# A change to a kernel

A Trainium2 kernel in raw Bass. Each change is traced through the code before it is run; then its result is given, and at the end why.

## The kernel

This version passes the check below. Parts that the changes do not touch are left out, as marked.

~~~python
from contextlib import ExitStack
import numpy as np
import concourse.bass as bass
from concourse import mybir
F32 = mybir.dt.float32
BF16 = mybir.dt.bfloat16
U32 = mybir.dt.uint32
ALU = mybir.AluOpType
ACT = mybir.ActivationFunctionType
AX = mybir.AxisListType.X
P = 128
NB = 32
# ... lines 13 to 23 left out
NH, DH = 4, 32
CH = 32
NP = NH * GB
# ... lines 27 to 31 left out
a_y/0 s_a a_ga/0 a_s0/0 a_km/0 s_m a_y/1 a_kt/0 a_err/0 a_s0/1 a_ga/1 a_km/1 a_dots/0 a_y/2 a_kt/1 s_x a_err/1 a_c/0
a_s0/2 c_v/0 a_dots/1 a_y/3 c_v/1 c_v/2 a_s1/0 a_out/0 a_ga/2 a_c/1 c_v/3 a_ga/3 a_km/2 a_y/6 a_s0/3 a_s1/1 a_y/7
a_out/1 a_km/3 a_kt/2 a_ga/6 a_kt/3 a_na/0 a_err/2 x_tr/0 a_na/1 a_dots/2 a_s0/6 a_km/6 x_v/0 a_ga/7 a_err/3 x_q/0
x_tr/1 a_s0/7 a_load/0 x_sc/0 a_kt/6 a_c/2 s_f a_dots/3 x_q/1 x_v/1 a_s1/2 x_ex/0 a_out/2 x_sc/1 a_km/7 a_c/3 x_pT/0
x_ex/1 x_pv/0 a_na/2 a_err/6 s_b1 x_pT/1 x_na/0 a_s1/3 s_w x_pv/1 x_hF/0 x_tr/2 s_b2 c_q/0 a_dots/6 a_kt/7 x_q/2 x_na/1
c_sc/0 c_ex/0 x_sc/2 a_err/7 a_out/3 x_hF/1 c_pT/0 x_ex/2 c_pv/0 c_q/1 a_c/6 a_na/3 c_sc/1 c_na/0 x_v/2 a_dots/7 s_y
s_g1 c_hF/0 x_pT/2 x_tr/3 c_w1/0 c_ex/1 a_s1/6 x_pv/2 x_q/3 x_na/2 c_ft/0 a_c/7 x_v/3 s_g2 a_out/6 x_sc/3 c_fa/0 x_hF/2
c_pT/1 a_s1/7 x_ex/3 s_g3 c_q/2 c_pv/1 a_na/6 a_out/7 c_sc/2 c_nb/0 x_pT/3 c_v/6 f_tr/0 c_na/1 s_g4 x_pv/3 f_lg/0 c_ex/2
x_tr/6 c_hF/1 f_lt/0 f_mu/0 x_na/3 f_hid.0-4/0 f_cnt/0 a_na/7 x_hF/3 x_q/6 f_hid.5/0 f_gl/0 x_tr/7 c_w1/1 c_q/3 x_sc/6
c_pT/2 c_sc/3 x_ex/6 c_ft/1 c_pv/2 f_gw/0 x_q/7 f_e.0-1/0 c_ex/3 f_e.2/0 x_sc/7 f_d.0/0 c_fa/1 f_d.1/0 x_pT/6 x_v/6
c_na/2 f_d.2/0 f_e.3/0 c_pT/3 x_ex/7 f_e.4-5/0 x_pv/6 c_pv/3 c_nb/1 f_d.3-5/0 f_tr/1 c_hF/2 f_lg/1 x_na/6 f_out/0 f_lt/1
x_v/7 c_w1/2 f_mu/1 x_pT/7 f_na/0 f_hid.0-1/1 b_tr/0 c_na/3 x_hF/6 x_pv/7 f_cnt/1 b_q/0 f_hid.2/1 f_gl/1 c_ft/2 c_hF/3
c_q/6 f_hid.3/1 b_k/0 x_na/7 b_v/0 f_gw/1 b_ks/0 c_sc/6 x_hF/7 f_hid.4/1 f_e.0/1 b_qs/0 b_vs/0 f_e.1/1 c_fa/2 c_q/7
f_hid.5/1 c_ex/6 f_d.0/1 f_e.2-3/1 f_d.1/1 c_sc/7 c_w1/3 f_e.4/1 c_nb/2 f_e.5/1 f_d.2/1 b_sh/0 c_pT/6 a_load/1 f_d.3/1
c_ft/3 b_ez/0 f_d.4-5/1 c_ex/7 f_tr/2 f_out/1 c_pv/6 b_q2/0 f_lg/2 b_k2/0 f_lt/2 c_pT/7 c_fa/3 b_ss/0 f_mu/2 c_na/6
c_v/7 f_na/1 f_hid.0/2 c_hF/6 f_hid.1/2 b_qn/0 c_pv/7 c_nb/3 c_w1/6 f_hid.2/2 b_tr/1 f_cnt/2 f_tr/3 b_vT/0 b_gg/0 c_ft/6
f_lg/3 f_gl/2 b_k/1 b_q/1 c_na/7 c_fa/6 b_fir/0 b_kk/0 f_lt/3 b_v/1 f_hid.3/2 f_hid.0/3 f_mu/3 c_hF/7 f_hid.4/2 f_gw/2
b_ag/0 f_hid.1/3 c_w1/7 b_sol/0 a_load/2 b_x.0/0 f_e.0/2 b_x.1/0 f_e.1-2/2 b_ks/1 b_x.2/0 f_cnt/3 b_x.3/0 f_e.3/2 b_qs/1
b_x.4/0 c_nb/6 b_q2/1 f_e.4/2 b_x.5/0 f_hid.5/2 f_d.0-1/2 b_k2/1 b_ss/1 b_x.6/0 f_e.5/2 f_d.2-3/2 b_x.7/0 f_d.4/2 f_gl/3
b_vs/1 b_x.8/0 f_d.5/2 f_out/2 b_x.9/0 f_hid.2/3 b_x.10/0 c_ft/7 f_gw/3 b_vT/1 b_x.11/0 c_park/6 f_e.0/3 b_sh/1 b_x.12/0
f_e.1/3 b_x.13-14/0 b_qn/1 b_x.15/0 f_e.2/3 b_x.16/0 f_na/2 b_gg/1 b_x.17-18/0 f_hid.3/3 b_tr/2 b_x.19/0 b_v/2 b_x.20/0
f_hid.4/3 b_x.21/0 b_ez/1 b_vs/2 b_x.22-23/0 b_q/2 b_x.24/0 b_k/2 b_x.25/0 c_fa/7 a_load/3 b_x.26-27/0 b_fir/1 f_d.0/3
f_e.3/3 b_x.28/0 b_kk/1 b_x.29/0 f_e.4/3 b_sh/2 b_x.30/0 f_hid.5/3 b_x.31/0 f_d.1/3 f_e.5/3 b_x.32/0 b_qs/2 f_d.2/3
b_x.33-34/0 b_ez/2 b_ks/2 b_x.35-37/0 f_d.3/3 b_ag/1 b_sol/1 f_d.4/3 b_x.38/0 b_k2/2 b_x.39/0 f_d.5/3 f_out/3
b_x.40-43/0 c_nb/7 b_x.44/0 b_vT/2 b_x.45-51/0 b_x.0/1 b_x.52/0 b_x.1/1 b_q2/2 b_x.53/0 c_park/7 b_ss/2 b_x.2/1 f_na/3
b_x.54-56/0 b_tr/3 b_x.57-60/0 b_x.3/1 b_x.61/0 b_x.4-6/1 b_xo/0 b_qn/2 b_x.7/1 b_gg/2 b_rs/0 b_v/3 b_x.8-12/1 b_q/3
b_xt/0 b_vs/3 b_x.13/1 b_rl/0 b_x.14-16/1 b_k/3 b_qs/3 b_x.17-18/1 b_fir/2 b_u.0/0 b_x.19-20/1 b_kk/2 b_p.0/0 b_ks/3
b_x.21-22/1 b_u.1/0 b_x.23-31/1 b_p.1/0 b_x.32-33/1 b_k2/3 b_q2/3 b_sh/3 b_x.34-41/1 b_ez/3 b_x.42-44/1 b_ss/3
b_x.45-49/1 b_ag/2 b_u.2/0 b_sol/2 b_x.50-51/1 b_qn/3 b_x.52-53/1 b_gg/3 b_x.54-55/1 b_vT/3 b_x.0/2 b_fir/3 b_x.1/2
# ... lines 61 to 69 left out
b_x.55-57/3 b_u.1/2 b_x.58/3 b_lt/0 b_x.59/3 b_o/1 b_x.60/3 b_p.1/2 b_x.61/3 b_xo/3 b_oT/1 b_w/0 b_rs/3 b_mx.0/0 b_oF/1
b_xt/3 b_mx.1/0 b_u.2/2 b_mx.2-3/0 b_rl/3 b_ac/0 b_p.2/2 b_ms/0 b_at/2 b_r.0/1 b_u.3/2 b_u.0/3 b_on/0 b_us/2 y_v/0 y_k/0
b_p.0/3 b_nF/0 b_o/2 b_u.1/3 b_wo/0 a_load/4 b_oT/2 b_p.1/3 b_na/0 b_r.1/1 b_u.2/3 b_oF/2 a_y/4 y_tr/0 b_p.2/3 b_lg/1
b_u.3/3 b_at/3 y_q/0 b_lt/1 a_s0/4 b_w/1 b_mx.0/1 y_sc/0 b_mx.1-2/1 b_us/3 b_mx.3/1 y_ex/0 b_r.0/2 b_ac/1 b_r.1/2 b_o/3
b_lg/2 b_ms/1 a_ga/4 a_km/4 y_pT/0 a_kt/4 b_oT/3 y_k/1 b_on/1 a_err/4 b_lt/2 y_pv/0 b_nF/1 b_oF/3 b_w/2 b_mx.0-1/2
b_wo/1 a_dots/4 b_r.0/3 y_na/0 b_na/1 b_mx.2/2 a_load/5 b_mx.3/2 a_y/5 b_ac/2 b_ms/2 a_c/4 b_r.1/3 y_tr/1 g_tr/0 b_lg/3
a_ga/5 y_q/1 g_b0/0 b_on/2 a_s1/4 g_h.0/0 a_km/5 y_sc/1 b_nF/2 g_lg/0 a_out/4 b_wo/2 a_s0/5 g_d.0/0 a_kt/5 f_load/6
y_ex/1 g_h.1/0 y_v/1 g_h.2/0 a_na/4 a_err/5 y_pT/1 g_h.3/0 b_na/2 y_pv/1 x_tr/4 b_lt/3 a_dots/5 c_v/4 y_k/2 g_d.1/0
b_w/3 y_na/1 x_v/4 g_wd/0 g_h.4/0 y_tr/2 f_tr/6 y_v/2 b_mx.0/3 a_c/5 g_d.2/0 x_q/4 g_b1/0 g_tr/1 b_mx.1/3 y_q/2 x_sc/4
b_mx.2/3 g_h.5/0 a_s1/5 y_sc/2 g_h.0/1 g_d.3/0 b_mx.3/3 y_ex/2 g_b0/1 x_ex/4 a_out/5 g_d.0/1 f_hid.0/6 g_h.1/1 y_pT/2
g_h.2/1 x_pT/4 g_h.3/1 a_na/5 g_b1/1 f_hid.1/6 c_v/5 g_b2/0 g_d.1/1 g_h.6/0 b_ac/3 x_pv/4 g_d.4/0 g_h.4/1 x_na/4 g_d.5/0
g_h.7/0 y_pv/2 x_tr/5 g_b3.0/0 g_h.8/0 x_q/5 b_ms/3 x_hF/4 x_v/5 g_b2/1 y_na/2 g_e1/0 c_q/4 x_sc/5 g_d.2/1 g_b3.0/1
x_ex/5 g_d.6/0 g_e0/0 c_sc/4 g_b3.1/0 g_lg/1 c_ex/4 g_d.7-8/0 g_b4/0 x_pT/5 g_tr/2 b_on/3 g_wd/1 y_k/3 g_h.9/0 c_pT/4
# ... lines 83 to 86 left out
g_b6/1 g_b7/0 g_b3.1/2 g_d.3/2 g_e2/0 f_mu/4 g_wd/2 y_na/3 g_d.6/1 f_hid.0/4 c_fa/5 g_h.9/1 g_b4/2 g_h.4/2 g_tr/3
g_h.5/2 g_e0/2 f_hid.1-2/4 c_nb/5 g_d.7/1 f_cnt/4 f_hid.3/4 g_b0/3 g_b5/2 f_tr/5 f_gl/4 f_hid.2/7 f_hid.4/6 g_lg/3
g_d.8/1 f_hid.4/4 f_lg/5 f_gw/4 g_st/0 g_b7/1 f_lt/5 f_hid.3/7 f_hid.0/5 f_e.0/4 f_hid.1/5 f_e.1/4 f_mu/5 f_hid.2/5
f_hid.4/7 g_b1/3 g_e2/1 f_hid.5/6 g_d.4/2 g_b6/2 g_h.6/2 f_e.2/4 g_b2/3 g_d.9/1 g_h.7/2 g_na/0 f_d.0/4 f_cnt/5 f_d.1/4
f_gl/5 f_e.3/4 g_wd/3 g_d.5/2 f_hid.5/4 g_h.0/3 f_e.4-5/4 f_d.2/4 f_gw/5 g_h.8/2 g_b7/2 f_e.0/5 f_lg/6 g_e3/1 g_e1/2
f_hid.3/5 f_d.3/4 g_st/1 f_d.4/4 f_lt/6 f_d.5/4 f_e.1/5 g_d.6/2 f_out/4 f_e.2/5 g_h.9/2 f_mu/6 g_d.7/2 g_b3.0/3
g_h.1-2/3 f_na/4 f_hid.4/5 g_d.8/2 f_e.3-4/5 b_tr/4 f_d.0/5 g_d.9/2 g_out/0 g_b3.1/3 f_cnt/6 g_e3/2 f_hid.5/5 f_gl/6
b_v/4 f_e.5/5 b_k/4 b_vs/4 f_d.1-2/5 g_na/1 g_b4/3 b_q/4 f_d.3/5 g_d.0/3 f_d.4/5 g_h.3/3 f_gw/6 f_d.5/5 g_b5/3 b_qs/4
g_e2/2 g_d.1/3 g_st/2 b_ks/4 f_e.0-1/6 b_k2/4 g_d.2/3 b_sh/4 f_lg/7 f_out/5 g_h.4/3 f_e.2/6 g_b6/3 f_e.3/6 g_h.5/3
f_d.0/6 g_d.3/3 f_na/5 f_e.4/6 f_lt/7 f_e.5/6 g_d.4-5/3 b_tr/5 f_mu/7 f_d.1-2/6 b_q2/4 g_out/1 g_h.6/3 b_v/5 f_d.3/6
b_vT/4 g_e0/3 f_d.4/6 b_ss/4 b_vs/5 f_d.5/6 b_sh/5 f_out/6 b_ez/4 g_h.7/3 g_d.6/3 g_e1/3 b_qn/4 g_na/2 g_h.8/3 f_cnt/7
b_k/5 g_out/2 b_gg/4 g_h.9/3 f_na/6 f_gl/7 b_ks/5 b_q/5 b_fir/4 g_b7/3 f_gw/7 g_e2/3 b_kk/4 f_e.0-1/7 b_qs/5 g_d.7/3
b_q2/5 b_k2/5 f_e.2-3/7 g_d.8/3 b_ag/4 g_d.9/3 b_tr/6 g_e3/3 b_vT/5 f_e.4/7 g_st/3 b_q/6 b_v/6 b_ss/5 b_sol/4 b_ez/5
b_k/6 b_x.0-1/4 b_vs/6 b_x.2-5/4 b_qn/5 b_ks/6 g_na/3 b_x.6-9/4 b_gg/5 b_x.10-14/4 b_qs/6 b_x.15-17/4 b_fir/5
b_x.18-19/4 b_kk/5 f_d.0/7 b_x.20/4 f_d.1-2/7 b_sh/6 b_x.21-28/4 b_q2/6 b_x.29/4 f_d.3/7 b_ag/5 b_k2/6 b_x.30/4
f_hid.5/7 b_x.31/4 b_ss/6 f_e.5/7 b_x.32-33/4 f_d.4/7 b_x.34/4 b_ez/6 b_x.35/4 b_sol/5 b_x.36-37/4 f_d.5/7 b_x.38/4
f_out/7 b_x.39-42/4 b_x.0/5 b_x.43-44/4 b_x.1/5 b_x.45-46/4 b_x.2/5 b_x.47/4 g_out/3 b_x.3/5 b_x.48/4 b_x.4/5 b_x.49/4
b_qn/6 b_x.50/4 b_vT/6 b_x.5/5 b_x.51/4 b_x.6/5 b_x.52/4 b_x.7/5 b_x.53/4 b_x.8/5 b_x.54/4 f_na/7 b_x.9/5 b_x.55/4
# ... lines 105 to 109 left out
b_x.9/6 b_ez/7 b_x.54/5 b_k2/7 b_x.10/6 b_x.55/5 b_x.11/6 b_x.56/5 b_x.12/6 b_x.57/5 b_x.13/6 b_x.58/5 b_x.14/6 b_x.59/5
b_x.15/6 b_x.60/5 b_ss/7 b_x.16/6 b_x.61/5 b_x.17-18/6 b_qn/7 b_x.19-20/6 b_u.2/4 b_x.21/6 b_xo/5 b_x.22-23/6 b_rs/5
# ... lines 112 to 117 left out
b_x.42-45/7 b_u.1/6 b_x.46/7 b_lt/4 b_x.47-53/7 b_w/4 b_x.54/7 b_r.0/5 b_p.1/6 b_x.55/7 b_mx.0/4 b_x.56/7 b_u.2/6
b_x.57/7 b_mx.1/4 b_x.58/7 b_mx.2/4 b_x.59/7 b_mx.3/4 b_x.60/7 b_p.2/6 b_x.61/7 b_ac/4 b_r.1/5 b_xo/7 b_u.3/6 b_ms/4
b_us/6 b_at/6 b_on/4 b_lg/5 b_rs/7 y_k/4 y_v/4 b_o/6 b_lt/5 b_xt/7 b_nF/4 b_oT/6 b_w/5 b_mx.0/5 b_rl/7 b_wo/4 b_oF/6
b_mx.1/5 b_u.0/7 b_r.0/6 b_na/4 b_p.0/7 b_mx.2-3/5 b_ac/5 b_u.1/7 b_r.1/6 b_ms/5 b_p.1/7 b_u.2/7 b_lg/6 y_tr/4 b_p.2/7
b_lt/6 b_u.3/7 b_at/7 b_us/7 y_q/4 y_k/5 y_sc/4 y_v/5 b_on/5 b_w/6 y_ex/4 b_o/7 b_mx.0/6 b_nF/5 y_pT/4 b_oT/7 b_mx.1/6
b_wo/5 y_pv/4 b_oF/7 b_mx.2-3/6 b_na/5 y_na/4 b_ac/6 b_r.0/7 b_ms/6 b_r.1/7 y_tr/5 g_tr/4 b_on/6 b_lg/7 y_q/5 g_b0/4
b_nF/6 b_lt/7 g_h.0/4 y_sc/5 g_h.1/4 b_w/7 y_ex/5 g_b1/4 b_wo/6 g_d.0/4 g_h.2/4 b_mx.0/7 y_pT/5 g_d.1/4 g_b2/4 b_na/6
g_h.3/4 b_mx.1/7 g_d.2/4 g_h.4/4 y_tr/6 y_pv/5 y_k/6 b_mx.2-3/7 y_q/6 g_d.3-4/4 g_h.5/4 y_na/5 g_b3.0/4 g_h.6/4 g_lg/4
b_ac/7 y_sc/6 b_ms/7 g_tr/5 g_b3.1/4 y_v/6 y_ex/6 g_wd/4 b_on/7 g_b0/5 g_b4/4 g_h.0/5 b_nF/7 y_pT/6 g_h.1/5 g_d.5/4
g_e0/4 b_wo/7 g_b1/5 g_b5/4 g_d.0/5 y_pv/6 y_k/7 g_d.1/5 g_b2/5 g_d.6/4 b_na/7 g_h.2/5 y_na/6 y_tr/7 g_h.3/5 g_tr/6
g_e1/4 y_q/7 g_h.0/6 g_d.2/5 g_lg/5 y_v/7 y_sc/7 g_wd/5 y_ex/7 g_b0/6 g_h.1/6 y_pT/7 g_h.2/6 g_h.7/4 g_h.4/5 y_pv/7
g_b1/6 g_b3.0/5 g_b6/4 g_b3.1/5 g_d.3/5 g_h.5/5 g_d.0/6 y_na/7 g_h.8/4 g_h.3/6 g_tr/7 g_b4/5 g_d.7/4 g_h.0-1/7 g_e0/5
g_b0/7 g_h.2/7 g_d.0/7 g_b2/6 g_h.3/7 g_b5/5 g_b7/4 g_d.1/7 g_b6/5 g_b3.0/6 g_h.6/5 g_h.4/7 g_d.2/7 g_d.1/6 g_b3.1/6
g_b1/7 g_h.5/7 g_h.9/4 g_h.4/6 g_d.4/5 g_h.7/5 g_b2/7 g_d.3/7 g_lg/6 g_d.2/6 g_e2/4 g_h.6/7 g_d.8/4 g_d.5/5 g_wd/6
g_h.5/6 g_b4/6 g_b3.0/7 g_b5/6 g_d.3/6 g_h.8/5 g_d.6/5 g_d.9/4 g_b7/5 g_b3.1/7 g_d.7/5 g_lg/7 g_e1/5 g_b6/6 g_h.9/5
g_h.6/6 g_wd/7 g_e3/4 g_e2/5 g_d.4/6 g_b7/6 g_d.8/5 g_e2/6 g_e0/6 g_h.7/6 g_d.5/6 g_st/4 g_d.9/5 g_b4/7 g_e1/6 g_d.6/6
# ... lines 134 to 172 left out
for _name, _n in (("a_y", 1), ("a_s0", 1), ("a_km", 1), ("a_kt", 1), ("a_ga", 1), ("a_err", 1), ("a_dots", 1), ("a_s1", 1), ("x_tr", 1),
                  ("x_q", 1), ("x_v", 1), ("c_v", 1), ("x_pT", 1), ("x_hF", 1), ("c_q", 1),
                  ("c_pT", 1), ("c_hF", 1), ("c_w1", 1), ("f_tr", 1), ("f_lg", 1), ("f_lt", 1), ("f_gw", 1), ("f_e", 6),
                  ("b_tr", 1), ("b_q", 1), ("b_k", 1), ("b_v", 1), ("b_ss", 1), ("b_vT", 1), ("b_qn", 1),
                  ("b_u", 4), ("b_p", 3), ("b_o", 1), ("b_oT", 1),
                  ("b_oF", 1), ("b_r", 2), ("b_lg", 1), ("b_lt", 1), ("b_mx", 4), ("b_nF", 1), ("b_wo", 1),
# ... lines 179 to 201 left out
    def wait_ge(self, sem, value):
        if value > self.seen.get(sem, 0):
            self.e.wait_ge(sem, value)
            self.seen[sem] = value
    def link(self):
        self.n += 1
        return self.done, 1
    def settle(self):
        self.wait_ge(self.done, self.n)
# ... lines 211 to 227 left out
def hd(ap):
    return ap.rearrange("p (q d) -> p q d", d=DH)
def rep(ap, n):
    return ap.unsqueeze(2).to_broadcast([ap.shape[0], ap.shape[1], n])
def rep_b(ap):
    return ap.unsqueeze(1).to_broadcast([P, GB, ap.shape[1]])
def flat(ap):
    return ap.rearrange("p a b c -> p (a b c)") if len(ap.shape) == 4 else ap.rearrange("p a b -> p (a b)")
# ... lines 236 to 240 left out
def program(nc, ctx, dram, cols, out):
# ... lines 242 to 244 left out
    def sem(name):
        if name not in sems:
            sems[name] = ctx.enter_context(nc.semaphore(name))
        return sems[name]
# ... lines 249 to 252 left out
    def slot(g, i, n=1):
        first = (g % NA * NSLOT + (i + NSLOT // 2 * (g // NA)) % NSLOT) * GT
        return pool[:, first:first + n * GT]
# ... lines 256 to 258 left out
    def rank(steps, below=99):
        at = {}
        for entry in order:
            if entry[0] in steps and entry[1] < below:
# ... lines 263 to 268 left out
    for p_ in ("l0a", "const", "rows", "once_l0", "l0x", "l0f", "l1a", "once_rows", "once_l1", "l1x", "l1f"):
        n_ = sum(width for _, width in cols[p_].values())
# ... lines 271 to 298 left out
    small = {}
    for i_ in range(NA):
# ... lines 301 to 303 left out
        for g_, own, first in ((i_, 0, 40), (i_ + NA, 800, 844)):
# ... lines 305 to 315 left out
            v_.update(carve(tile, 40, ss=(GB, NH), rr=(GB, NH), z=(GB, 8), gg=(NH, GB),
                            padj=(GB, NH), cm=(GB, NH), rq=(GB, NH), wt=(GB, 20), mq=(NP,), ms=(NP,), inverse=(GB, NH)))
# ... lines 318 to 340 left out
    def sync(e):
# ... lines 342 to 419 left out
        def b_ms(g, k):
# ... lines 421 to 428 left out
        steps = dict(c_park=c_park, f_load=f_load, b_sh=b_sh, b_ag=b_ag, b_sol=b_sol, b_xo=b_xo, b_xt=b_xt, b_rs=b_rs, b_rl=b_rl, b_ms=b_ms, g_out=g_out)
# ... lines 430 to 459 left out
        for name, k, g in order:
            if name == "a_load" and g >= NA and g not in EARLY:
                a_load(g, k)
            if name in steps:
                steps[name](g, k)
        for a in range(NA):
            o.wait_ge(sem(f"out{a}"), 16 * (NG // NA))
    def tensor(e):
# ... lines 468 to 551 left out
        def a_y(g, k):
            landed(o, "l0a")
            o.wait_ge(*loaded("xF_in", g))
            f = begin("a_y", g)
# ... lines 556 to 560 left out
        def a_s0(g, k):
            got("a_y", g)
# ... lines 563 to 590 left out
        def a_dots(g, k):
            o.wait_ge(sem("squares"), nth[g])
            f = begin("a_dots", g)
            e.matmul(f.ap[:, 0:3 * GB], ones, flat(small[g]["vec"]), start=True, stop=True).then_inc(f.filled, 1)
# ... lines 595 to 763 left out
        def b_qn(g, k):
            got("b_ss", g)
            f = begin("b_qn", g)
# ... lines 767 to 782 left out
        def by_head(step, g, i):
            heads_f = [begin(step, g, f"h{h}") for h in range(NH)]
            for b in range(GB):
                for h in range(NH):
                    r_ = slice(DH * h, DH * h + DH)
# ... lines 788 to 794 left out
        def b_p(g, k):
# ... lines 796 to 799 left out
            for b in range(GB):
                for h in range(NH):
                    q = h * GB + b
                    m = e.matmul(f.ap[CH * h:CH * h + CH, DH * b:DH * b + DH], kkt[0:CH * c, q, CH * c:CH * c + CH],
                                 hd(slot(g, 14))[0:CH * c, q, :], start=True, stop=True)
            m.then_inc(f.filled, 1)
        def b_u(g, k):
# ... lines 807 to 812 left out
            for b in range(GB):
                for h in range(NH):
                    h_, n = slice(CH * h, CH * h + CH), b * 4 + c
                    m = e.matmul(f.ap[h_, DH * b:DH * b + DH], hd(slot(g, 13))[h_, n, :], hd(slot(g, 12))[h_, c * GB + b, :],
# ... lines 817 to 821 left out
        def b_o(g, k):
# ... lines 823 to 826 left out
            for b in range(GB):
                for h in range(NH):
                    q = h * GB + b
                    m = e.matmul(f.ap[DH * h:DH * h + DH, part(b)], hd(slot(g, 14))[:, q, :], att[:, q, :], start=True, stop=True)
# ... lines 831 to 853 left out
        def b_lt(g, k):
            got("b_lg", g)
            f = begin("b_lt", g)
            e.transpose(f.ap[:, 0:P], slot(g, 15)[:, 0:P], ident).then_inc(f.filled, 1)
        def b_mx(g, k):
            got("b_fir", g, f"h{k}")
            turn(begin("b_mx", g, "s", k), slot(g, 3 + k))
# ... lines 861 to 963 left out
        steps = dict(s_a=s_a, s_x=s_x, s_b1=s_b1, s_w=s_w, s_y=s_y, s_g1=s_g1, s_g2=s_g2, s_g3=s_g3,
                     a_y=a_y, a_s0=a_s0, a_km=a_km, a_kt=a_kt, a_ga=a_ga, a_err=a_err, a_dots=a_dots, a_c=a_c, a_s1=a_s1, a_out=a_out,
# ... lines 966 to 968 left out
                     b_tr=b_tr, b_q=b_q, b_k=b_k, b_v=b_v, b_ss=b_ss, b_vT=b_vT, b_qn=b_qn, b_fir=b_fir, b_kk=b_kk,
                     b_p=b_p, b_u=b_u, b_at=b_at, b_o=b_o, b_oT=b_oT, b_oF=b_oF, b_r=b_r, b_lg=b_lg, b_lt=b_lt, b_mx=b_mx,
# ... lines 971 to 973 left out
        for name, k, g in order:
            if name in steps:
                steps[name](g, k)
    def vector(e):
        o = Own(e, sem("vector_done"))
# ... lines 979 to 999 left out
        def s_a(g, k):
# ... lines 1001 to 1012 left out
            e.tensor_tensor(t_["m0col2"], rate_rows[:, :, :], rep(hb[:, 0:2], GB), ALU.mult).then_inc(*o.link())
            o.settle()
            e.tensor_reduce(rate_bias[:, :], flat(t_["m0col2"]), AX, ALU.add).then_inc(made, 1)
# ... lines 1016 to 1027 left out
        def s_b1(g, k):
# ... lines 1029 to 1031 left out
            e.tensor_copy(flat(taps[:, 1:3, :]), f.ap[:, 0:8]).then_inc(f.emptied, 1)
            e.tensor_copy(taps[:, 0, :], wt("l1a", "q_taps")).then_inc(made, 1)
        def s_w(g, k):
# ... lines 1035 to 1038 left out
            e.tensor_copy(flat(taps_by_row[:, :, :]), f.ap[:, 0:4 * nfg]).then_inc(f.emptied, 1)
# ... lines 1040 to 1155 left out
        def a_c(g, k):
# ... lines 1157 to 1161 left out
            got(fill("a_y", g))
            e.tensor_tensor(y, y, rep(c1, HALF), ALU.mult).then_inc(*o.link())
            o.wait_ge(f.filled, f.n)
            o.settle()
            e.tensor_tensor(t, u, rep(c2, HALF), ALU.mult).then_inc(f.emptied, 1)
# ... lines 1167 to 1219 left out
        def f_lt(g, k):
# ... lines 1221 to 1235 left out
            e.scalar_tensor_tensor(out=flat(lim), in0=flat(lim), scalar=0.2, in1=flat(gap), op0=ALU.mult,
                                   op1=ALU.is_ge).then_inc(*o.link())
            e.tensor_scalar(flat(gap), flat(gap), 0.0, None, ALU.max).then_inc(sem("gap_made"), 1)
# ... lines 1239 to 1245 left out
        def f_mu(g, k):
# ... lines 1247 to 1253 left out
            e.tensor_tensor(flat(gap), flat(gap), flat(lim), ALU.mult).then_inc(*o.link())
# ... lines 1255 to 1257 left out
            e.tensor_reduce(flat(mult), gap.rearrange("p a b c -> p (a b) c"), AX, ALU.add).then_inc(*o.link())
# ... lines 1259 to 1265 left out
            e.tensor_tensor(cs[:, :, 0:3], cs[:, :, 0:3], rep(tot, 3), ALU.is_lt).then_inc(*o.link())
# ... lines 1267 to 1280 left out
            e.tensor_tensor(rw, rw, rep(tot, 8), ALU.mult).then_inc(*o.link())
        def f_cnt(g, k):
# ... lines 1283 to 1296 left out
            e.tensor_tensor(gl, gl, rep(mxe, 9), ALU.subtract).then_inc(sem("logits_made"), 1)
        def f_gl(g, k):
# ... lines 1299 to 1305 left out
            e.tensor_tensor(gl, gl, rep(mxe, 9), ALU.mult).then_inc(*o.link())
# ... lines 1307 to 1309 left out
            e.tensor_tensor(rw, rw, rep(mxe, 8), ALU.mult).then_inc(*o.link())
# ... lines 1311 to 1337 left out
        def b_qn(g, k):
            v, f = small[g], full("b_qn", g)
# ... lines 1340 to 1344 left out
        def b_gg(g, k):
            v = small[g]
            ss, z, gg, padj, cm = (v[n] for n in ("ss", "z", "gg", "padj", "cm"))
# ... lines 1348 to 1353 left out
            e.tensor_scalar(padj, z[:, :, 4:8], 0.09, 0.9, ALU.mult, ALU.add).then_inc(*o.link())
            o.settle()
            e.tensor_tensor(padj, padj, z[:, :, 4:8], ALU.mult).then_inc(*o.link())
            o.settle()
            e.tensor_scalar(cm, padj, -1.0, 1.0, ALU.mult, ALU.add).then_inc(*o.link())
        def b_kk(g, k):
            o.settle()
            for h in range(NH // 2, NH):
                f = full("b_kk", g, f"h{h}")
                e.tensor_tensor(b4(slot(g, 8 + h)), b4(f.ap), rep(small[g]["gg"][:, h, :], P), ALU.mult).then_inc(f.emptied, 1)
# ... lines 1364 to 1368 left out
            tmp = small[g]["sol_t"][:, 0:nm * ni].rearrange("p (m i) -> p m i", m=nm)
            if k == 0 and not second:
                chunked(o, g, "triangles")
                e.tensor_copy(slot(g, 12), wt("const", "unit_rows")).then_inc(*o.link())
                solving[g] = o.n
            o.wait_ge(o.done, solving[g])
            if second:
                m = e.tensor_tensor(x[:, 0:nm, k + 1:], x[:, 0:nm, k + 1:], tmp, ALU.subtract)
                if k == CH - 2:
                    m.then_inc(sem("solved"), 1)
                    return
            else:
                m = e.tensor_tensor(tmp, x[:, 0:nm, k:k + 1].to_broadcast([P, nm, ni]),
                                    a[:, k, k + 1:].unsqueeze(1).to_broadcast([P, nm, ni]), ALU.mult)
            m.then_inc(*o.link())
            solving[g] = o.n
        def b_xo(g, k):
            rhs = slot(g, 14).rearrange("p (h b d) -> p b h d", h=NH, b=GB)
            got(fill("b_vT", g))
            o.wait_ge(sem("key_norm"), g + 1)
            e.tensor_tensor(rhs, slot(g, 2).rearrange("p (b h d) -> p b h d", b=GB, h=NH),
                            small[g]["rr"].unsqueeze(3).to_broadcast([P, GB, NH, DH]), ALU.mult).then_inc(
                sem("rhs_made"), 1)
        def b_p(g, k):
            f, rest = full("b_p", g, "s", k), slot(g, 12)[:, P * (k + 1):P * (k + 2)]
            e.tensor_tensor(rest, rest, f.ap[:, 0:P], ALU.subtract).then_inc(f.emptied, 1)
        def b_u(g, k):
            f, r_ = full("b_u", g, "s", k), slice(CH * k, CH * k + CH)
            for h in range(NH // 2, NH):
                m = e.tensor_copy(slot(g, 14)[r_, part(h)], f.ap[CH * h:CH * h + CH, 0:P])
            m.then_inc(sem("u_halves"), 1)
        def b_at(g, k):
            for h in range(NH):
                f = full("b_at", g, f"h{h}")
                e.tensor_tensor(b4(slot(g, 8 + h)), b4(f.ap), rep_b(up), ALU.mult).then_inc(f.emptied, 1)
        def b_us(g, k):
            f, u = fill("b_u", g, "s", 3), hd(slot(g, 14))
            o.wait_ge(f.emptied, f.n)
            e.tensor_tensor(u, u, rep(flat(small[g]["gg"]), DH), ALU.mult).then_inc(sem("u_scaled"), 1)
        def b_oT(g, k):
            f = full("b_oT", g)
            o.wait_ge(sem("q_norm"), g + 1)
            e.tensor_tensor(hd(slot(g, 13)), hd(f.ap), rep(flat(small[g]["rq"]), DH), ALU.mult).then_inc(f.emptied, 1)
        def b_lt(g, k):
            v, f = small[g], full("b_lt", g)
            w, mq = v["wt"], v["mq"]
            w3, w4 = w.rearrange("p b (h i) -> p (b h) i", i=5), w.rearrange("p b (h i) -> p b h i", i=5)
            e.tensor_tensor(w, f.ap[:, 0:P].rearrange("p (b e) -> p b e", b=GB)[:, :, 0:20], rep_b(wt("rows", "rb2")),
                            ALU.add).then_inc(f.emptied, 1)
            got(f)
            e.tensor_tensor(w4, w4, itau[:, :].unsqueeze(1).unsqueeze(3).to_broadcast([P, GB, NH, 5]), ALU.mult).then_inc(
                *o.link())
            o.settle()
            e.tensor_reduce(mq, w3, AX, ALU.max).then_inc(*o.link())
            o.settle()
            e.tensor_tensor(w3, w3, rep(mq, 5), ALU.subtract).then_inc(sem("mix_made"), 1)
        def b_w(g, k):
            v = small[g]
            w3, mq = v["wt"].rearrange("p b (h i) -> p (b h) i", i=5), v["mq"]
            o.wait_ge(sem("mix_exp"), g + 1)
            e.tensor_reduce(mq, w3, AX, ALU.add).then_inc(*o.link())
            o.settle()
            e.reciprocal(mq, mq).then_inc(*o.link())
            o.settle()
            e.tensor_tensor(mq, mq, flat(v["cm"]), ALU.mult).then_inc(*o.link())
            o.settle()
            e.tensor_tensor(w3, w3, rep(mq, 5), ALU.mult).then_inc(*o.link())
            o.settle()
            e.tensor_tensor(hd(slot(g, 11)), hd(slot(g, 13)), rep(w3[:, :, 4], DH), ALU.mult).then_inc(*o.link())
        def halves(g, i):
            p = slot(g, i, 2).rearrange("p (q f u) -> p q f u", f=4, u=8)
            return p[:, :, 0:2, :], p[:, :, 2:4, :]
        def b_mx(g, k):
            f, shp = full("b_mx", g, "s", k), [P, NP, 4, 8]
            share = small[g]["wt"].rearrange("p b (h i) -> p (b h) i", i=5)[:, :, 0:4].unsqueeze(3).to_broadcast(shp)
            e.tensor_tensor(slot(g, 3 + k).rearrange("p (q f u) -> p q f u", f=4, u=8),
                            f.ap.rearrange("p (q f u) -> p q f u", f=4, u=8), share, ALU.mult).then_inc(f.emptied, 1)
            if k == 3:
                got(f)
                got(fill("b_mx", g, "s", 2))
# ... lines 1449 to 1458 stand in the diff
            o.settle()
            e.tensor_tensor(acc, acc, slot(g, 12), ALU.add).then_inc(sem("o_summed"), 1)
        def b_ms(g, k):
            v = small[g]
            o.wait_ge(sem("o_squared"), g + 1)
            e.tensor_reduce(v["ms"], hd(slot(g, 13)), AX, ALU.add).then_inc(*o.link())
            o.settle()
            e.tensor_scalar(v["ms"], v["ms"], 1.0 / DH, 1e-5, ALU.mult, ALU.add).then_inc(sem("o_square"), 1)
        def b_on(g, k):
            o.wait_ge(sem("o_norm"), g + 1)
            e.tensor_tensor(hd(slot(g, 11)), hd(slot(g, 11)), rep(small[g]["ms"], DH), ALU.mult).then_inc(
                sem("o_scaled"), 1)
        def b_wo(g, k):
            f = full("b_wo", g)
            e.tensor_tensor(slot(g, 0), f.ap, slot(g, 0), ALU.add).then_inc(f.emptied, 1)
            got(f)
            stats("b_wo", g, slot(g, 0))
        def y_v(g, k):
            got(fill("s_y", -1, "bo"))
            f = full("y_v", g)
            e.tensor_tensor(b4(slot(g, 5)), b4(f.ap), rep_b(bo_all[:, :]), ALU.add).then_inc(f.emptied, 1)
        def y_sc(g, k):
            v, f = small[g], full("y_sc", g)
            e.tensor_reduce(v["mx"], b4(f.ap), AX, ALU.min).then_inc(sem("y_max"), 1)
        def y_ex(g, k):
            v = small[g]
            got(fill("y_sc", g))
            e.reciprocal(v["sums"], v["sums"]).then_inc(*o.link())
        def y_pv(g, k):
            f = full("y_pv", g)
            o.settle()
            add_scaled(f, slot(g, 0), slot(g, 0), small[g]["sums"])
            got(f)
            stats("y_pv", g, slot(g, 0))
        def g_b0(g, k):
            got(fill("s_g2", -1, "bce"))
            lg = small[g]["lf"]
            for i, label in enumerate(("low", "high")):
                f, b_ = full("g_b0", g, label), slice(2 * i, 2 * i + 2)
                both = f.ap[:, 0:264].rearrange("p (b t) -> p b t", b=2)
                e.tensor_tensor(lg[:, b_, 0:4], both[:, :, P:], rbias[:, :].unsqueeze(1).to_broadcast([P, 2, 4]), ALU.add)
                e.tensor_tensor(b4(slot(g, 2))[:, b_, :], both[:, :, 0:P], bce[:, :].unsqueeze(1).to_broadcast([P, 2, P]),
                                ALU.add).then_inc(f.emptied, 1)
            got(fill("g_b0", g, "low"))
            got(f)
            stats("g_b0", g, slot(g, 2))
        def g_lg(g, k):
            v, f = small[g], fill("g_b0", g, "high")
            lg, top, wl, we, pr2 = (v[n] for n in ("lf", "top2", "wl", "we", "pr2"))
            e.memset(lg[:, :, 4:8], -BIG).then_inc(*o.link())
            o.settle()
            got(f)
            for b in range(GB):
                m = e.max(top[:, b, :], lg[:, b, :])
            m.then_inc(*o.link())
            o.settle()
            e.tensor_tensor(wl[:, :, 1:2], top[:, :, 1:2], top[:, :, 0:1], ALU.subtract).then_inc(sem("lead_made"), 1)
            for b in range(GB):
                m = e.max_index(v["idx2"][:, b, :], top[:, b, :], lg[:, b, :])
            m.then_inc(*o.link())
            o.settle()
            e.tensor_copy(v["idf2"], v["idx2"][:, :, :]).then_inc(*o.link())
            o.settle()
            iota = rep_b(wt("const", "iota", 0, 4))
            e.tensor_tensor(we, v["idf2"][:, :, 0:1].to_broadcast([P, GB, 4]), iota, ALU.is_equal)
            e.tensor_tensor(pr2, v["idf2"][:, :, 1:2].to_broadcast([P, GB, 4]), iota, ALU.is_equal).then_inc(
                sem("experts_chosen"), 1)
        def g_h(g, k):
            if k < 4:
                gated("g_h", slot(g, 4 + k % 3), g, k)
        def g_b4(g, k):
            stats("g_b4", g, full("g_b4", g).ap)
        def add_expert(g, i, f):
            o.wait_ge(f.filled, f.n)
            o.wait_ge(sem("expert_weights"), g + 1)
            if g in added:
                got(added[g])
            add_scaled(f, slot(g, 0), slot(g, 0), small[g]["we"][:, :, i])
            added[g] = f
        def g_e0(g, k):
            add_expert(g, 0, fill("g_d", g, "s", 0))
        def g_e1(g, k):
            add_expert(g, 1, fill("g_d", g, "s", 4))
# ... lines 1542 to 1548 left out
        steps = dict(s_a=s_a, s_m=s_m, s_x=s_x, s_f=s_f, s_b1=s_b1, s_w=s_w, s_b2=s_b2, s_y=s_y, s_g1=s_g1, s_g2=s_g2, s_g3=s_g3,
                     a_s0=a_s0, a_ga=a_ga, a_kt=a_kt, a_err=a_err, a_c=a_c, a_out=a_out,
                     x_sc=x_sc, x_ex=x_ex, x_pv=x_pv, c_sc=c_sc, c_ex=c_ex, c_pv=c_pv,                      c_w1=c_w1, c_ft=c_ft, c_fa=c_fa, f_hid=f_hid, f_lt=f_lt, f_mu=f_mu, f_cnt=f_cnt,
                     f_gl=f_gl, f_e=f_e, f_out=f_out, b_q=b_q, b_k=b_k, b_v=b_v, b_qn=b_qn,
                     b_kk=b_kk, b_gg=b_gg, b_x=b_x, b_xo=b_xo, b_p=b_p, b_u=b_u, b_at=b_at, b_us=b_us, b_oT=b_oT, b_lt=b_lt, b_w=b_w,
                     b_mx=b_mx, b_ac=b_ac, b_ms=b_ms, b_on=b_on, b_wo=b_wo, y_v=y_v, y_sc=y_sc, y_ex=y_ex,
                     y_pv=y_pv, g_b0=g_b0, g_lg=g_lg, g_h=g_h, s_g4=s_g4,
                     g_b4=g_b4, g_e0=g_e0, g_e1=g_e1, g_e2=g_e2, g_e3=g_e3, g_st=g_st, )
        for name, k, g in order:
            if name in steps:
                steps[name](g, k)
    def scalar(e):
# ... lines 1561 to 1586 left out
        def a_y(g, k):
            evacuate("a_y", g, 2)
# ... lines 1589 to 1612 left out
        def a_dots(g, k):
            f = full("a_dots", g)
            e.activation(flat(small[g]["dots"]), f.ap[:, 0:3 * GB], ACT.Copy).then_inc(f.emptied, 1)
# ... lines 1616 to 1678 left out
        def f_mu(g, k):
            gap = flat(small[g]["gap"])
            o.wait_ge(sem("gap_made"), g + 1)
            e.activation(gap, gap, ACT.Exp, scale=-1.0).then_inc(sem("gap_exp"), 1)
        def f_gl(g, k):
# ... lines 1684 to 1721 left out
        def b_gg(g, k):
            f, z = fill("b_qn", g), small[g]["z"]
# ... lines 1724 to 1755 left out
        def b_w(g, k):
            w = small[g]["wt"]
            o.wait_ge(sem("mix_made"), g + 1)
# ... lines 1759 to 1784 left out
        def g_wd(g, k):
# ... lines 1786 to 1835 left out
        steps = dict(a_na=a_na, x_na=x_na, c_na=c_na, c_fa=c_fa, c_nb=c_nb, f_na=f_na, b_na=b_na,
                     y_na=y_na, g_b1=g_b1, g_b5=g_b5, g_na=g_na,
                     s_b2=s_b2, a_y=a_y, a_s0=a_s0, a_ga=a_ga, a_km=a_km, a_err=a_err, a_dots=a_dots, a_s1=a_s1, x_tr=x_tr, x_q=x_q, x_v=x_v, x_ex=x_ex,
                     x_pT=x_pT, x_hF=x_hF, c_q=c_q, c_v=c_v, c_ex=c_ex, c_pT=c_pT, c_hF=c_hF, c_w1=c_w1, f_tr=f_tr, f_lg=f_lg, b_lg=b_lg,
                     f_hid=f_hid, f_mu=f_mu, f_gl=f_gl, f_gw=f_gw, b_tr=b_tr, b_q=b_q, b_k=b_k, b_v=b_v, b_ks=b_ks, b_vs=b_vs, b_k2=b_k2,
                     b_qs=b_qs, b_q2=b_q2, b_gg=b_gg, b_ss=b_ss, b_vT=b_vT, b_fir=b_fir, b_kk=b_kk, b_u=b_u,
                     b_o=b_o, b_oF=b_oF, b_r=b_r, b_w=b_w, b_ac=b_ac, b_nF=b_nF, y_k=y_k, y_tr=y_tr, y_q=y_q, y_ex=y_ex,
                     y_pT=y_pT, g_tr=g_tr, g_wd=g_wd, g_h=g_h, g_b2=g_b2, g_b3=g_b3, g_b6=g_b6)
        for name, k, g in order:
            if name in steps:
                steps[name](g, k)
    def gpsimd(e):
        o = Own(e, None)
        ended = {}
        def settle():
            for name, value in ended.items():
                o.wait_ge(sem(name), value)
        def mark(name, value):
            ended.clear()
            ended[name] = value
            return sem(name), 1
        def root(g, k, step):
# ... lines 1858 to 1862 left out
            e.tensor_scalar(r, mv[:, :, 1], eps, None, ALU.add).then_inc(*mark("variance_raised", n_var[step, 0, g]))
            settle()
            e.tensor_tensor(r, r, half[:, 0:GB], ALU.pow).then_inc(*mark("inverse_std", n_var[step, 0, g]))
            settle()
            e.tensor_tensor(nm, nm, r, ALU.mult).then_inc(*mark("mean_scaled", n_var[step, 0, g]))
        def a_y(g, k):
            sq = small[g]["sq"][0:HALF, :]
            settle()
            o.wait_ge(sem("square_sums"), nth[g])
            e.tensor_tensor(sq, sq, inv_half[0:HALF, 0:GB], ALU.pow).then_inc(*mark("square_root", nth[g]))
        def a_dots(g, k):
            v, n = small[g], 13 * nth[g] - 13
            c1, c2, nn, qq, ea, gate, dots, sq = (v[x] for x in ("c1", "c2", "nn", "qq", "ea", "gate", "dots", "mkv"))
            def step(op, i):
                op.then_inc(*mark("update_steps", n + i))
                settle()
            settle()
            f = fill("a_err", g)
            o.wait_ge(f.emptied, f.n)
            step(e.tensor_scalar(gate, gate, 0.5, 0.5, ALU.mult, ALU.add), 1)
            e.tensor_tensor(c1, ea[:, GB:], gate, ALU.mult)
            step(e.tensor_tensor(c2, gate, ea[:, 0:GB], ALU.mult), 2)
            step(e.tensor_scalar(c1, c1, 1.0, None, ALU.add), 3)
            e.tensor_tensor(nn, c1, c1, ALU.mult)
            step(e.tensor_tensor(qq, c1, c2, ALU.mult), 4)
            e.tensor_tensor(nn, nn, m0all[:, 0:1].to_broadcast([P, GB]), ALU.mult)
            e.tensor_scalar(qq, qq, 2.0, None, ALU.mult)
            o.wait_ge(sem("squares"), nth[g])
            step(e.tensor_tensor(sq, c2, c2, ALU.mult), 5)
            f = fill("a_dots", g)
            o.wait_ge(f.emptied, f.n)
            e.tensor_tensor(qq, qq, dots[:, 0, :], ALU.mult)
            step(e.tensor_tensor(gate, dots[:, 1, :], dots[:, 2, :], ALU.mult), 6)
            e.tensor_tensor(nn, nn, qq, ALU.add)
            step(e.tensor_tensor(sq, sq, gate, ALU.mult), 7)
            step(e.tensor_tensor(nn, nn, sq, ALU.add), 8)
            step(e.tensor_scalar(nn, nn, 0.0, None, ALU.max), 9)
            step(e.tensor_tensor(nn, nn, inv_half[:, 0:GB], ALU.pow), 10)
            step(e.tensor_scalar(nn, nn, 1e-6, None, ALU.add), 11)
            step(e.tensor_tensor(nn, nn, minus_one[:, :], ALU.pow), 12)
            step(e.tensor_scalar(nn, nn, 30.0, 1.0, ALU.mult, ALU.min), 13)
            e.tensor_tensor(c2, c2, v["err"], ALU.mult).then_inc(*mark("update_error", nth[g]))
            settle()
            e.tensor_tensor(c1, c1, nn, ALU.mult)
            e.tensor_tensor(c2, c2, nn, ALU.mult).then_inc(*mark("update_scaled", nth[g]))
        def f_mu(g, k):
            settle()
            o.wait_ge(sem("mask_begun"), g + 1)
            for b in range(GB):
                i = g * GB + b
                step = ("mask_made", g + 1) if b == GB - 1 else ("taken_summed", 3 * g + b + 1)
                e.tensor_tensor(carry[:, i + 1, :], carry[:, i, :], small[g]["taken"][:, b, :], ALU.add).then_inc(*mark(*step))
                settle()
        def f_gl(g, k):
            gl, top = small[g]["gl"], small[g]["top"][:, :, 0:27].rearrange("p b (i e) -> p b i e", i=3)
            settle()
            o.wait_ge(sem("shares_made"), g + 1)
            for i in range(3):
                step = ("thirds_begun", 4 * g + 2 * i + 1) if i < 2 else ("thirds_made", g + 1)
                e.tensor_copy(top[:, :, i, :], gl).then_inc(*mark(*step))
                if i < 2:
                    settle()
                    e.tensor_tensor(gl, gl, top[:, :, i, :], ALU.subtract).then_inc(*mark("thirds_begun", 4 * g + 2 * i + 2))
                    settle()
        def b_ez(g, k):
            cells = slot(g, 8, 4).rearrange("p (q t) -> p q t", t=P)[:, :, 0:3]
            settle()
            o.wait_ge(made, MADE["s_b2"])
            o.wait_ge(sem(f"shifted{g % NA}"), 64 * (g // NA + 1))
            e.tensor_tensor(cells, cells, shift_col[:, 0:3].unsqueeze(1).to_broadcast([P, NP, 3]), ALU.mult).then_inc(
                *mark("edge_zeroed", g + 1))
        def b_qn(g, k):
            v = small[g]
            settle()
            o.wait_ge(sem("key_square"), g + 1)
            e.tensor_tensor(v["rr"], v["ss"], inv_half[:, 0:NP].rearrange("p (b e) -> p b e", b=GB), ALU.pow).then_inc(
                *mark("key_norm", g + 1))
            f, rq = fill("b_qn", g), v["rq"]
            settle()
            o.wait_ge(f.emptied, f.n)
            e.tensor_tensor(rq, rq, half[:, 0:NP].rearrange("p (b e) -> p b e", b=GB), ALU.pow).then_inc(
                *mark("q_norm", g + 1))
        def b_mx(g, k):
            if k != 1:
                return
            settle()
            for i in range(2):
                f = fill("b_mx", g, "s", i)
# ... lines 1951 to 1956 stand in the diff
            o.wait_ge(sem("o_square"), g + 1)
            e.tensor_tensor(ms, ms, half[:, 0:NP], ALU.pow).then_inc(*mark("o_norm", g + 1))
        def g_wd(g, k):
            v = small[g]
            wl, we, pr2 = v["wl"], v["we"], v["pr2"]
            settle()
            o.wait_ge(sem("lead_exp"), g + 1)
            e.tensor_scalar(wl[:, :, 0:1], wl[:, :, 1:2], 1.0, None, ALU.add).then_inc(*mark("weight_steps", 4 * g + 1))
            settle()
            e.tensor_tensor(wl[:, :, 0], wl[:, :, 0], minus_one[:, :], ALU.pow).then_inc(*mark("weight_steps", 4 * g + 2))
            settle()
            o.wait_ge(sem("experts_chosen"), g + 1)
            e.tensor_tensor(wl[:, :, 1:2], wl[:, :, 1:2], wl[:, :, 0:1], ALU.mult)
            e.tensor_tensor(we, we, wl[:, :, 0:1].to_broadcast([P, GB, 4]), ALU.mult).then_inc(*mark("weight_steps", 4 * g + 3))
            settle()
# ... lines 1972 to 1978 stand in the diff
            e.memset(ap, value).then_inc(*mark("constants", i + 1))
        for name, k, g in order:
            if name in STATS:
                root(g, k, name)
            if name in steps:
                steps[name](g, k)
    with nc.Block() as block:
        block.sync(sync)
        block.tensor(tensor)
        block.vector(vector)
        block.scalar(scalar)
        block.gpsimd(gpsimd)
def _pack(inp):
    a = {k: np.asarray(v) for k, v in inp.items()}
    f = np.float32
    def col(x, n=1):
        return x.reshape(n, P).T
    def tiles(x):
        return x.reshape(-1, P, x.shape[1]).transpose(1, 0, 2).reshape(P, -1)
    t, s = np.arange(P)[:, None], np.arange(P)[None, :]
    rank = (np.arange(8)[None, :] >= np.arange(TOPK)[:, None]).astype(f).reshape(1, -1)
    expert = np.zeros((P, NHT * P), f)
    for r in range(27):
        e = r % 9
        lo = 64 * e
        expert[r, lo:lo + (64 if e < 8 else 256)] = 1.0
    const = dict(ident=np.eye(P, dtype=f), ones=np.ones((P, P), f), upto=(t <= s).astype(f),
                 cmask=np.where(s > t, f(-BIG), f(0)), rank_ge=np.repeat(rank, P, 0),
                 iota=np.repeat(np.arange(8, dtype=f)[None], P, 0),
                 unit_rows=np.repeat(np.stack([np.eye(32, dtype=f)[h::2].reshape(-1) for h in (0, 1)]), 64, 0),
                 heads=np.repeat(np.eye(NH, dtype=f), DH, 0))
    rows = dict(gate_bias=np.concatenate([a["L0_attn_eta_b"], a["L0_attn_alpha_b"], a["L0_attn_gate_b"]]),
                gamma=a["L0_xattn_gamma"], beta=a["L0_xattn_beta"],
                log_tau=a["L1_attn_log_tau"], bo=a["L1_xattn_bo"],
                ce_bo=a["L1_ffn_ce_bo"], router_b=a["L1_ffn_router_b"], load_balancer=a["L1_ffn_load_balancer"],
                id_b=a["L1_attn_id_gate_b"], rb2=a["L1_attn_router_b2"])
    once_rows = dict(k_conv=a["L1_attn_k_conv_w"].T[::-1],
                     v_conv=a["L1_attn_v_conv_w"].T[::-1])
    rows, once_rows = ({k: v.reshape(1, -1) for k, v in r.items()} for r in (rows, once_rows))
    l0a = dict(m0T=a["L0_attn_M_init"].T, w1T=a["L0_attn_vg_w1"].T, w2T=a["L0_attn_vg_w2"].T,
               eta=col(a["L0_attn_eta_w"]), alpha=col(a["L0_attn_alpha_w"]), gate=col(a["L0_attn_gate_w"]))
    x = "L0_xattn_"
    once_l0 = dict(wqT=a[x + "Wq"].T, wkT=a[x + "Wk"].T, wcqT=a[x + "Wcq"].T, wckT=a[x + "Wck"].T, expert=expert)
    l0x = dict(wv=a[x + "Wv"],
               wcv=a[x + "Wcv"], w1=a[x + "W1"], b1=col(a[x + "b1"]), gamma=col(a[x + "gamma"]),
               beta=col(a[x + "beta"]))
    x = "L0_ffn_"
    l0f = dict(router=a[x + "gate_w"].T,
               gate=np.concatenate([a[x + "dyn_gate_w"].reshape(512, P), a[x + "sh_gate_w"].reshape(256, P)]).T,
               up=np.concatenate([a[x + "dyn_up_w"].reshape(512, P), a[x + "sh_up_w"].reshape(256, P)]).T,
               down=tiles(np.concatenate([a[x + "dyn_down_w"].transpose(0, 2, 1).reshape(512, P),
                                          a[x + "sh_down_w"].transpose(0, 2, 1).reshape(256, P)])))
    x = "L1_attn_"
    fir = []
    for fi, kg in FIR_GROUPS:
        taps = a[x + f"fir_w{FIRS[fi]}"].reshape(P, FIRS[fi])[:, ::-1]
        taps = np.concatenate([taps, np.zeros((P, 4 * ((FIRS[fi] + 3) // 4) - FIRS[fi]), f)], 1)
        for c in range(4):
            fir.append(taps[32 * c:32 * c + 32, 4 * kg:4 * kg + 4].T.reshape(P, 1))
    once_l1 = dict(wq=a[x + "Wq"], wk=a[x + "Wk"], wv=a[x + "Wv"], fir=np.concatenate(fir, 1),
                   eye32=np.tile(np.eye(32, dtype=f), (4, 1)), x_wv=a["L1_xattn_Wv"], x_woT=a["L1_xattn_Wo"].T)
    l1a = dict(q_taps=a[x + "q_conv_w"][:, ::-1],
               wb_id=np.concatenate([a[x + "Wb"], a[x + "id_gate_W"]], 1), rw1=tiles(a[x + "router_W1"]),
               rb1=col(a[x + "router_b1"], 2), rw2=tiles(a[x + "router_W2"]),
               onw=np.tile(a[x + "o_norm_w"], NH).reshape(P, 1), wo=a[x + "Wo"])
    x = "L1_xattn_"
    l1x = dict(wqT=a[x + "Wq"].T, wkT=a[x + "Wk"].T, bq=col(a[x + "bq"]),
               bk=col(a[x + "bk"]), bv=col(a[x + "bv"]))
    x = "L1_ffn_"
    once_l1.update(me_eqT=a[x + "me_eq_w"].T, me_wvT=a[x + "me_wv"].T, me_woT=a[x + "me_wo"].T,
                   c1w=a[x + "me_c1w"], synT=a[x + "ce_syn_w"].T, ce_wvT=a[x + "ce_wv"].T, ce_wo=a[x + "ce_wo"])
    eb = np.zeros((P, P), f)
    for e, n in ((1, "me_c2b"), (2, "ce_gen_b"), (3, "ml_b2")):
        eb[e] = a[x + n]
    l1f = dict(router=a[x + "router_w"], sw1=a[x + "sw_w1"], sw3=a[x + "sw_w3"], sw2=tiles(a[x + "sw_w2"]),
               c2w=tiles(a[x + "me_c2w"]), me_eq_b=col(a[x + "me_eq_b"]), me_bv=col(a[x + "me_bv"]),
               me_bo=col(a[x + "me_bo"]), c1b=col(a[x + "me_c1b"], 2),
               ce_syn_b=col(a[x + "ce_syn_b"]),
               ce_bv=col(a[x + "ce_bv"]), n1g=col(a[x + "ce_n1g"]), n1b=col(a[x + "ce_n1b"]),
               f1w=a[x + "ce_f1w"], f1b=col(a[x + "ce_f1b"], 2), f2w=tiles(a[x + "ce_f2w"]),
# ... lines 2059 to 2062 left out
    for name, d in dict(const=const, rows=rows, l0a=l0a, l0x=l0x, l0f=l0f, l1a=l1a, l1x=l1x, l1f=l1f,
# ... lines 2064 to 2068 left out
        arrays[name] = np.ascontiguousarray(np.concatenate(list(d.values()), 1))
# ... lines 2070 to 2087 left out
~~~

## The check

Each version is built for the chip and then run in the instruction-level simulator with its race detector on. The run must end, and the outputs must be finite and agree with the reference within bounds. A version can fail by a data race, a semaphore race, a deadlock, NaN or inf, wrong values, a read of memory that it has not written, or a refusal by the build. The simulator fills memory that was never written with NaN and refuses most reads of bytes that still belong to an earlier tile. The race detector takes semaphore waits and drains, with what follows from them, as order. Queue order serves between TensorE's matmuls and transposes, except in the row-tile case below; on another engine it does not order a compute instruction's write after an earlier compute instruction's read, whatever the distance. It also counts as data races, when nothing orders them, two engines on one PSUM bank and 32-partition quadrant, reads included; two matmuls from different row tiles of one tiling mode into one bank and quadrant; and two Pool instructions in which different Q7 cores both read or both write the same 16 partitions, the cores being counted from each operand's start partition. A wait on an engine's compute instruction covers its earlier compute instructions. Most reads of SBUF or PSUM bytes last written under another tensor's name are refused, padding included.

## Change 1, to the kernel above

~~~diff
--- before.py
+++ after.py
@@ -1449,10 +1449,9 @@
                 low, high = halves(g, 5)
                 e.tensor_tensor(low, low, high, ALU.add).then_inc(*o.link())
         def b_ac(g, k):
-            acc, t = slot(g, 11), slot(g, 13)
-            e.tensor_tensor(hd(t), hd(slot(g, 2)), rep(flat(small[g]["padj"]), DH), ALU.mult).then_inc(*o.link())
-            o.settle()
-            e.tensor_tensor(acc, acc, t, ALU.add).then_inc(*o.link())
+            acc = slot(g, 11)
+            o.wait_ge(sem("values_passed"), g + 1)
+            e.tensor_tensor(acc, acc, slot(g, 2), ALU.add).then_inc(*o.link())
             o.wait_ge(sem("paths_summed"), g + 1)
             p = slot(g, 3, 4).rearrange("p (r q f u) -> p r q f u", q=NP, f=4, u=8)
             e.tensor_tensor(slot(g, 12).rearrange("p (q r u) -> p r q u", r=4, u=8), p[:, :, :, 0, :], p[:, :, :, 1, :], ALU.add).then_inc(*o.link())
@@ -1951,6 +1950,12 @@
                 o.wait_ge(f.emptied, f.n)
             p = slot(g, 3, 2).rearrange("p (q f u) -> p q f u", f=4, u=8)
             e.tensor_tensor(p[:, :, 0:2, :], p[:, :, 0:2, :], p[:, :, 2:4, :], ALU.add).then_inc(*mark("paths_summed", g + 1))
+        def b_lt(g, k):
+            values = hd(slot(g, 2))
+            settle()
+            o.wait_ge(sem("mix_made"), g + 1)
+            e.tensor_tensor(values, values, rep(flat(small[g]["padj"]), DH), ALU.mult).then_inc(
+                *mark("values_passed", g + 1))
         def b_ms(g, k):
             ms = small[g]["ms"]
             settle()
@@ -1972,7 +1977,7 @@
             e.tensor_tensor(pr2, pr2, wl[:, :, 1:2].to_broadcast([P, GB, 4]), ALU.mult).then_inc(*mark("weight_steps", 4 * g + 4))
             settle()
             e.tensor_tensor(we, we, pr2, ALU.add).then_inc(*mark("expert_weights", g + 1))
-        steps = dict(a_y=a_y, a_dots=a_dots, f_mu=f_mu, f_gl=f_gl, b_ez=b_ez, b_qn=b_qn, b_mx=b_mx, b_ms=b_ms, g_wd=g_wd)
+        steps = dict(a_y=a_y, a_dots=a_dots, f_mu=f_mu, f_gl=f_gl, b_ez=b_ez, b_qn=b_qn, b_lt=b_lt, b_mx=b_mx, b_ms=b_ms, g_wd=g_wd)
         for i, (ap, value) in enumerate(((half[:, :], -0.5), (inv_half[:, :], 0.5), (carry[:, 0, :], 0.0), (minus_one[:, :], -1.0),
                                          *((small[i_]["top"], 0.0) for i_ in range(NA)))):
             settle()
~~~

### Trace

1. The hunks in order.
   - Hunk 1, vector `b_ac`: the product `slot(g, 13) = slot(g, 2) * padj`, its link and the `o.settle()` after it go. A wait on `values_passed` at `g + 1` comes in, and `acc` (slot 11) now adds slot 2 directly.
   - Hunk 2, Pool: a new `b_lt` scales slot 2 in place by `padj`, after `mix_made`, and marks `values_passed`.
   - Hunk 3, Pool: `b_lt=b_lt` joins `steps`.
   - No tile, bank or shape is added.

2. Operands of the new Pool instruction. `hd(slot(g, 2))` is [128, 16, 32], as 512 columns divided by 32 give 16. `rep(flat(padj), DH)` takes (GB, NH) = 16 values and broadcasts each over 32. Both operands are SBUF. Of the memory spaces, the Trainium skill's GPSIMD page bars that engine from PSUM only, so neither operand is barred by where it lies. The product is the same as the removed one: q runs as b * 4 + h in both, as `b_xo` also reads slot 2 as `(b h d)`. The arithmetic of `acc` is therefore unchanged, provided nothing else needs the unscaled slot 2 later.

3. Is slot 2 filled, and are its unscaled readers finished, when Pool writes? For g = 0, vector `b_xo` runs `got(fill("b_vT", g))` and reads slot 2 into slot 14. Later in the same vector stream, `b_lt` ends with `.then_inc(sem("mix_made"), 1)`. Pool waits `mix_made >= 1`. A wait on an engine's compute instruction covers its earlier compute instructions, so the read in `b_xo` and the fill it waited for are both ordered before the Pool write. `padj` is written by vector `b_gg`, also earlier than `b_lt`. Closed for the printed readers; the tensor bodies of `b_fir` and `b_vT` are left out.

4. Counts and a possible cycle. `b_lt` appears in `order` for g = 0, 1, 2, 3, and later 4, 5, 6, 7. `mix_made` rises 1, 2, ... 8, one increment per call, all on vector. `values_passed` rises by one per call, 1 through 8, all on Pool. At g = 0 the wait value is 1, at g = 4 it is 5, at g = 7 it is 8. The Pool body for a group stands at the same place in `order` as the vector `b_lt` that feeds it, and the consumer `b_ac` stands later. Vector does not need `values_passed` before raising `mix_made` for that group. No cycle shows.

5. Pool neighbours. `settle()` waits on the last marked Pool instruction, and the new instruction replaces that mark by its own. Every operand begins at partition 0 and covers all 128, so each Q7 core works on its own 16 partitions. The next Pool body, `b_mx` at k = 1, begins with `settle()`. The Pool side closes.

6. Reads after the Pool write. `o.wait_ge(sem("values_passed"), g + 1)` stands directly before `acc` adds slot 2, which closes that read. `g_b0` overwrites slot 2 on vector afterwards. The add in `b_ac` carries `o.link()`, and the unchanged `o.settle()` before the last add waits on it, so the later overwrite is ordered too.

7. The removed `o.settle()`: which pending vector writes did it cover? There are three candidates: the product in slot 13 (gone), slot 11 written by `b_w`, and the in-place `low` sum at the end of `b_mx`.
   - Slot 11: `b_w` ends with a write to `slot(g, 11)` carrying `o.link()`. `b_mx` at k = 3 then runs `got(f)`, where `f` is emptied by vector's own product for k = 3. In `b_wo` the same `got(f)` stands between a vector write of slot 0 and `stats` on it, so it waits on the emptying instruction. That instruction is later on vector than `b_w`, and a wait covers earlier ones. The read of `acc` is ordered.
   - Slots 5 and 6: these need the next step.

8. Is the `low` write finished before `b_ac` reads it? At k = 3 the lines are `low, high = halves(g, 5)` and `e.tensor_tensor(low, low, high, ALU.add).then_inc(*o.link())`. `halves(g, 5)` spans slots 5 and 6, and `low` is the f = 0, 1 columns of each 32. This write comes after both `got` calls, so neither covers it.
   In `b_ac` after the change, the vector sequence is:
   - wait `values_passed`;
   - `acc += slot 2`;
   - wait `paths_summed`;
   - `p = slot(g, 3, 4)`, and the add reading `p[:, :, :, 0, :]` and `p[:, :, :, 1, :]`.
   With four slots from 3, `r` = 2 and 3 are slots 5 and 6, and f = 0, 1 is exactly `low`. The bytes coincide.

9. Does either wait imply the `low` write? `values_passed` comes from Pool after `mix_made`, raised in vector `b_lt`, long before. `paths_summed` comes from Pool `b_mx`, which beyond its `settle()` waits only `f.emptied` for fills i = 0 and 1; its sum covers slots 3 and 4. Both are causally before the `low` write. In the old version `o.settle()` waited on `vector_done` up to `o.n`, which included the link of `low`; that was the only such wait in the two bodies ahead of the read. The remaining `o.settle()` in `b_ac` comes after the read.

10. Could another vector step between `b_mx.3` and `b_ac` settle it?
    - g = 0: `order` has `b_mx.2-3/0 b_rl/3 b_ac/0`. `b_rl` is a step of the sync queue, not in vector's `steps`. The two bodies are adjacent on vector.
    - g = 2: `b_mx.3/2 a_y/5 b_ac/2`; `a_y` is not in vector's `steps`.
    - g = 5: `b_mx.2-3/5 b_ac/5`, adjacent.
    - g = 7: `g_lg/4` lies between and does settle, so that group closes.
    Group 0 is already uncovered.

11. Does vector queue order serve? The Trainium skill's VectorE page says the DRAIN does not make a same-engine read after a write safe without a semaphore. It also reports that one intervening DVE op removed the staleness on the chip, and here the `acc` add does intervene. The check, however, accepts semaphore waits and drains as order and, among compute instructions, gives queue order only to TensorE's matmuls and transposes, the row-tile case apart. The one intervening add carries no wait on `low`'s link. The write and the read of slots 5 and 6 are unordered for the detector.

12. Slot 12 and slot 13. The write to slot 12 and its read remain separated by `o.settle()`. Slot 13 loses a vector write; the `b_w` read of slot 13 precedes `o_summed` on the same engine. Neither adds a fault.

13. Weighing. The move of the product to Pool is itself ordered and numerically equal. The removed settle also served the `low` sum of `b_mx`, and group 0 meets that hole on every schedule. The forecast is a data race on vector between the in-place add into slots 5 and 6 and the first path sum of `b_ac`.

Verdict before the run: it fails with a data race (chance of passing: 5 in 100).

### Result

The version failed with a data race.

~~~text
RaceCondition: Single-core race (core 0)
READ(pool) without proper synchronization with prior op WRITE(pool) which is DVE instruction #1146, but this READ is only synchronized with DVE instructions through #1145.
Prior Instruction I-8576 : DVE TensorTensor wait:S[bank3_emptied]>=47 out=[dt.float32@pool_set+2560:[[32768, 128], [32, 32], [1, 16]]] in=[dt.float32@pool_set+2560:[[32768, 128], [32, 32], [1, 16]], dt.float32@pool_set+2576:[[32768, 128], [32, 32], [1, 16]]] op=AluOpType.add  update:S[vector_done]++1
Current Instruction I-8580 : DVE TensorTensor wait:S[paths_summed]>=1 out=[dt.float32@pool_set+6144:[[32768, 128], [8, 4], [32, 16], [1, 8]]] in=[dt.float32@pool_set+1536:[[32768, 128], [32, 64], [1, 8]], dt.float32@pool_set+1544:[[32768, 128], [32, 64], [1, 8]]] op=AluOpType.add  update:S[vector_done]++1
~~~

## Trying a fix

Steps 8 to 10 found this fault: I-8576, DVE #1146, is the `low` sum at pool_set+2560 (slot 5), and I-8580 reads from pool_set+1536 (slot 3) across it, synchronized only through #1145. `b_ac` needs its first `o.settle()` back, without the moved product.

~~~diff
--- before.py
+++ after.py
@@ -1451,4 +1451,5 @@
         def b_ac(g, k):
             acc = slot(g, 11)
+            o.settle()
             o.wait_ge(sem("values_passed"), g + 1)
             e.tensor_tensor(acc, acc, slot(g, 2), ALU.add).then_inc(*o.link())
~~~

At entry to `b_ac`, `o.n` already counts the link of `low`, so the settle waits for #1146 before any path sum, in every group. It also covers the write of slot 11 by `b_w`. No increment or space is added, and the wait is on vector's own finished work, so no deadlock follows. The remaining risk is a left-out reader of slot 2 that races with the scaling on Pool; step 3 makes that unlikely. Chance of passing: 90 in 100.

The patched version passed the check.

The run confirms that the added `o.settle()` cures the fault, and with it that the `padj` scaling can stay on Pool; the patched version was not run on a chip. The wait stands ahead of the `acc` add too, which needs slots 11 and 2 only, so that add again waits for the `low` sum, as it did before the change. The move of the product to Pool is kept; of the lines that the change removed, only the settle returns.

## Why change 1 failed

The deciding rule is the check's: among the engines' compute instructions, queue order serves only between TensorE's matmuls and transposes, the row-tile case apart, so on vector a read needs a wait or a drain that reaches the earlier write. Before the change the settle after the slot 13 product was that wait; the product's removal took it along. On a chip, the measurement that step 11 cites leaves harm unsettled.

The trace in hindsight. The forecast was right, by the right cause. Steps 8 to 10 decided it: the bytes of `low`, the two waits that do not reach it, and the adjacency in group 0.

Step 5 is false in "The next Pool body, `b_mx` at k = 1": for group 3, `b_lt/3 a_dots/5` puts Pool `a_dots` next, which also begins with `settle()`. Step 9 says too much in "Both are causally before the `low` write": in group 0 no printed line orders either Pool increment before `low`; the vector instructions on which they rest do come before it. Its conclusion, that neither wait covers `low`, stands.

Step 7 inferred what `got(f)` waits on, since its body is left out; the `bank3_emptied` wait printed on the `low` add supports it. Step 3 left `b_fir` and `b_vT` open; the patched version, which keeps the Pool scaling, clears them for the check.

To carry over. When work moves to another engine and its local settle goes with it, list every earlier write that the settle covered and whose bytes a later instruction touches, and every earlier read that it covered and whose bytes a later instruction overwrites, including those from the preceding step, and confirm that some remaining wait or drain reaches each of them before that instruction.
